# A change to a kernel

A Trainium2 kernel in Tile for eight cores. Each change is traced through the code before it is run; then its result is given, and at the end why.

## The inputs

From the reference program:

~~~python
kernel_name = 'mk_prb_d2_jaxref_r8_00fd4c'
~~~

The reference program's inputs, by name, type and shape, before any split over the cores:

~~~text
L0_attn_query: bfloat16 [2, 512, 256]
L0_attn_w_q: bfloat16 [256, 2048]
L0_attn_b_q: bfloat16 [2048]
L0_attn_w_k: bfloat16 [256, 2048]
L0_attn_b_k: bfloat16 [2048]
L0_attn_w_v: bfloat16 [256, 2048]
L0_attn_b_v: bfloat16 [2048]
L0_attn_w_o: bfloat16 [2048, 256]
L0_attn_b_o: bfloat16 [256]
L0_ffn_sim_matrix: bfloat16 [256, 32]
L0_ffn_gates: bfloat16 [32]
L0_ffn_w_q: bfloat16 [32, 64, 256]
L0_ffn_w_k: bfloat16 [32, 64, 256]
L0_ffn_w_v: bfloat16 [32, 64, 256]
L0_ffn_o_weights: bfloat16 [32, 64, 256]
L1_attn_Wq: bfloat16 [256, 256]
L1_attn_bq: bfloat16 [256]
L1_attn_Wk: bfloat16 [256, 256]
L1_attn_bk: bfloat16 [256]
L1_attn_Wv: bfloat16 [256, 256]
L1_attn_bv: bfloat16 [256]
L1_attn_Wo: bfloat16 [256, 256]
L1_attn_bo: bfloat16 [256]
L1_ffn_gate_weight: bfloat16 [8, 256]
L1_ffn_gate_up_proj: bfloat16 [8, 1024, 256]
L1_ffn_down_proj: bfloat16 [8, 256, 512]
~~~

## The kernel

This version passes the check below.

~~~python
import math
from contextlib import ExitStack, nullcontext
import ml_dtypes
import numpy as np
import concourse.bass as bass
import concourse.tile as tile
from concourse import mybir
from concourse.libnrt import (
    PhysicalAddress,
    get_dma_mask_from_physical,
    logical_to_physical_core_id,
)
BF = mybir.dt.bfloat16
F32 = mybir.dt.float32
U32 = mybir.dt.uint32
POOL = mybir.EngineType.Pool
ALU = mybir.AluOpType
ACTF = mybir.ActivationFunctionType
AX = mybir.AxisListType
NEG = -1e30
C8 = ("core_a", "core_b", "hbm")
C4 = ("core_b", "hbm")
def input_shard_spec():
    return {
        "L0_attn_query": ("core_a", None, None),
        "L0_attn_w_q": (None, C4),
        "L0_attn_b_q": (C4,),
        "L0_attn_w_k": (None, C4),
        "L0_attn_b_k": (C4,),
        "L0_attn_w_v": (None, C4),
        "L0_attn_b_v": (C4,),
        "L0_attn_w_o": (C4, None),
        "L1_ffn_gate_up_proj": (C8, None, None),
        "L1_ffn_down_proj": (C8, None, None),
    }
def _peers(arm):
    base = arm.logical - arm.logical % 8
    res = []
    for r in range(8):
        ph = logical_to_physical_core_id(base + r, arm.node_id_4)
        res.append((PhysicalAddress.from_phys(ph), get_dma_mask_from_physical(arm.pa.phys, ph)))
    return res
def _pick(masks, per):
    taken = 0
    res = [0] * len(masks)
    for k in sorted(range(len(masks)), key=lambda i: bin(masks[i]).count("1")):
        free = [e for e in range(16) if (masks[k] >> e) & 1 and not (taken >> e) & 1][:per]
        assert len(free) == per, (masks, per)
        res[k] = sum(1 << e for e in free)
        taken |= res[k]
    return res
def _consts():
    p = np.arange(128)
    ident = np.eye(128, dtype=np.float32)
    maskd = np.where(p[None, :] > p[:, None], NEG, 0.0).astype(np.float32)
    id2 = (p[:, None] % 64 == np.arange(64)[None, :]).astype(np.float32)
    id32 = (p[:, None] % 32 == np.arange(32)[None, :]).astype(np.float32)
    hm = (p[:, None] // 32 == (np.arange(64) // 16)[None, :]).astype(np.float32)
    blk4 = 0.25 * (p[:, None] // 16 == np.arange(4)[None, :]).astype(np.float32)
    cb = np.concatenate([ident, maskd, id2, id32, hm, blk4], axis=1).astype(ml_dtypes.bfloat16)
    inde = (p[:, None] // 4 == np.arange(32)[None, :]).astype(np.float32)
    tri = (np.arange(32)[None, :] < p[:, None] // 4).astype(np.float32)
    rm = (p[:, None] % 4 == np.arange(4)[None, :]).astype(np.float32)
    iota8 = np.tile(np.arange(8, dtype=np.float32)[None, :], (128, 1))
    par = 0.5 * np.stack([p < 64, p >= 64], axis=1).astype(np.float32)
    id33 = (p[:, None] == np.arange(33)[None, :]).astype(np.float32)
    cf = np.concatenate([inde, tri, rm, iota8, par, id33], axis=1).astype(np.float32)
    c = np.arange(224)
    maske = np.where(c[None, :] - 96 > (p % 32)[:, None], NEG, 0.0).astype(ml_dtypes.bfloat16)
    start = 2 ** (-2 ** (-(math.log2(16) - 3)))
    sl = np.array([start * start**i for i in range(16)], dtype=np.float32)
    parts = []
    rem = sl.astype(np.float64)
    for _ in range(3):
        s = rem.astype(np.float32).astype(ml_dtypes.bfloat16).astype(np.float64)
        parts.append(s)
        rem = rem - s
    qrow = np.zeros((6, 4, 4, 4, 32))
    for k in range(3):
        for g in range(4):
            for h in range(4):
                qrow[k, g, :, h, :] = parts[k][4 * g + h]
                qrow[3 + k, g, :, h, :] = parts[k][4 * g + h]
    krow = np.zeros((6, 2, 4, 2, 4, 32))
    for r in range(4):
        for n in range(4):
            pos = 128 * n + 32 * r + np.arange(32) - 511
            a = -256.0 * ((-pos) // 256)
            krow[0:3, n // 2, :, n % 2, r, :] = a
            krow[3:6, n // 2, :, n % 2, r, :] = pos - a
    qk = np.stack([qrow.reshape(6, 2048), krow.reshape(6, 2048)], axis=1).astype(ml_dtypes.bfloat16)
    return cb, cf, maske, qk
def kernel(tc, ins, outs):
    nc = tc.nc
    PE, ACT, DVE, GP, SP = nc.tensor, nc.scalar, nc.vector, nc.gpsimd, nc.sync
    ET = mybir.EngineType
    I = ins
    x = I["L0_attn_query"]
    out = outs[0]
    cb_np, cf_np, me_np, qk_np = _consts()
    cb_d = nc.inline_tensor(cb_np, name="cbd")
    cf_d = nc.inline_tensor(cf_np, name="cfd")
    me_d = nc.inline_tensor(me_np, name="med")
    qk_d = nc.inline_tensor(qk_np, name="qkd")
    XNS = 2200
    SC0 = 1.0 / math.sqrt(128.0)
    with (
        tc.sbuf_pool(name="sb", bufs=1) as sb,
        tc.sbuf_pool(name="wk", bufs=3) as wk,
        tc.psum_pool(name="psA", bufs=2) as psA,
        tc.psum_pool(name="psB", bufs=2) as psB,
        tc.psum_pool(name="psC", bufs=4) as psC,
        tc.manual_schedule(engines={ET.SP}),
    ):
        def T(shape, dt, name):
            return sb.tile(shape, dt, name=name)
        def two(shape, dt, name):
            return [T(shape, dt, name + "ab"[k]) for k in range(2)]
        recv1 = two([128, 2, 256], BF, "recv1")
        XT = two([128, 2, 2, 8, 32], BF, "XT")
        recvK = two([70, 4, 256], BF, "recvK")
        recvV = two([128, 2, 4, 65], BF, "recvV")
        recv3 = two([128, 4, 256], BF, "recv3")
        recv4 = two([64, 8, 256], BF, "recv4")
        xt = T([128, 4, 256], BF, "xt")
        xr = x[0].rearrange("(n p) c -> p n c", p=128)
        SP.dma_start(out=xt[:, 0:2, :], in_=xr[:, 0:2, :])
        ACT.dma_start(out=xt[:, 2:4, :], in_=xr[:, 2:4, :])
        cb = T([128, 420], BF, "cb")
        ACT.dma_start(out=cb[:], in_=cb_d[:, :])
        cf = T([128, 111], F32, "cf")
        brow = T([8, 128], BF, "brow")
        wsb = {}
        for nm in ("q", "k", "v"):
            wsb[nm] = T([128, 2, 512], BF, "w" + nm)
        SP.dma_start(out=wsb["q"][:], in_=I["L0_attn_w_q"].rearrange("(a p) f -> p a f", p=128))
        ACT.dma_start(out=wsb["k"][:], in_=I["L0_attn_w_k"].rearrange("(a p) f -> p a f", p=128))
        SP.dma_start(out=brow[0:4, :], in_=I["L0_attn_b_q"].rearrange("(h d) -> h d", d=128))
        SP.dma_start(out=brow[4:8, :], in_=I["L0_attn_b_v"].rearrange("(h d) -> h d", d=128))
        SP.dma_start(out=wsb["v"][:], in_=I["L0_attn_w_v"].rearrange("(a p) f -> p a f", p=128))
        simb = T([128, 2, 32], BF, "simb")
        SP.dma_start(out=simb[:], in_=I["L0_ffn_sim_matrix"].rearrange("(a p) e -> p a e", p=128))
        SP.dma_start(out=cf[:], in_=cf_d[:, :])
        gatb = T([128, 32], BF, "gatb")
        SP.dma_start(out=gatb[:], in_=I["L0_ffn_gates"].rearrange("(o e) -> o e", o=1).to_broadcast([128, 32]))
        for k in range(2):
            SP.dma_start(out=recvK[k][64:70].rearrange("p a b -> p (a b)"), in_=qk_d[:, 1, 1024 * k:1024 * k + 1024])
        brow1 = T([8, 64], BF, "brow1")
        for k, nm in enumerate(("bq", "bv")):
            SP.dma_start(out=brow1[4 * k:4 * k + 4, :], in_=I["L1_attn_" + nm].rearrange("(h d) -> h d", d=64))
        gw = T([8, 256], BF, "gw")
        SP.dma_start(out=gw[:], in_=I["L1_ffn_gate_weight"][:, :])
        bo = T([1, 2, 256], BF, "bo")
        SP.dma_start(out=bo[:, 0, :], in_=I["L0_attn_b_o"].rearrange("(o c) -> o c", o=1))
        SP.dma_start(out=bo[:, 1, :], in_=I["L1_attn_bo"].rearrange("(o c) -> o c", o=1))
        guT = T([128, 2, 1024], BF, "guT")
        dpT = T([128, 4, 256], BF, "dpT")
        for a in range(2):
            SP.dma_start_transpose(out=guT[:, a, :], in_=I["L1_ffn_gate_up_proj"][0][:, a * 128:(a + 1) * 128])
        for t in range(4):
            SP.dma_start_transpose(out=dpT[:, t, :], in_=I["L1_ffn_down_proj"][0][:, t * 128:(t + 1) * 128])
        wo = T([128, 4, 256], BF, "wo")
        SP.dma_start(out=wo[:], in_=I["L0_attn_w_o"].rearrange("(h p) f -> p h f", p=128))
        fv = T([128, 16, 256], BF, "fv")
        SP.dma_start(out=fv[:], in_=I["L0_ffn_w_v"].rearrange("e (s h) c -> (e s) h c", s=4))
        fo = T([128, 16, 256], BF, "fo")
        SP.dma_start(out=fo[:], in_=I["L0_ffn_o_weights"].rearrange("e (s h) c -> (e s) h c", s=4))
        jsp = SP.partition_id() % 4
        xo = two([64, 256], BF, "xo")
        xv = x[0].rearrange("(n j i) c -> n j i c", n=4, j=4)
        for n in range(4):
            SP.dma_start(out=xo[n // 2][32 * (n % 2):32 * (n % 2) + 32, :], in_=xv[n, bass.ds(jsp, 1)].rearrange("o i c -> (o i) c"))
        w1q = T([128, 2, 320], BF, "w1q")
        w1k = T([128, 2, 256], BF, "w1k")
        w1v = T([128, 2, 256], BF, "w1v")
        wo1 = T([64, 4, 256], BF, "wo1")
        for t, nm in ((w1k, "Wk"), (w1v, "Wv"), (w1q, "Wq")):
            SP.dma_start(out=t[:, :, 0:256], in_=I["L1_attn_" + nm].rearrange("(a p) f -> p a f", p=128))
        SP.dma_start(out=wo1[:], in_=I["L1_attn_Wo"].rearrange("(g p) f -> p g f", p=64))
        Qz = two([70, 4, 256], BF, "Qz")
        qkv = qk_d[:, 0, :].rearrange("p (g n c) -> p g n c", g=4, n=4)
        for k in range(2):
            SP.dma_start(out=Qz[k][64:70].rearrange("p g (n c) -> p g n c", n=2), in_=qkv[:, :, 2 * k:2 * k + 2, :])
        mask1 = T([128, 128], BF, "mask1")
        SP.dma_start(out=mask1[:], in_=me_d[:, bass.ds(96 - 32 * jsp, 128)])
        jdv = DVE.partition_id() % 4
        ident = cb[:, 0:128]
        maskd = cb[:, 128:256]
        id2 = cb[:, 256:320]
        id32 = cb[:, 320:352]
        hmk = cb[:, 352:416]
        blk4 = cb[0:64, 416:420]
        inde = cf[:, 0:32]
        tri = cf[:, 32:64]
        rm = cf[:, 64:68]
        iota8 = cf[:, 68:76]
        par = cf[:, 76:78]
        id33 = cf[0:33, 78:111]
        GP.memset(recv4[0][:], 0)
        warm = T([1, 1], F32, "warm")
        DVE.memset(warm[:], 0.0)
        ACT.activation(out=warm[:], in_=warm[:], func=ACTF.Exp)
        mh = T([128, 2], F32, "mh")
        GP.memset(mh[:], -0.5)
        mo = T([128, 1], F32, "mo")
        GP.memset(mo[:], -1.0)
        onesb = T([128, 128], BF, "onesb")
        DVE.memset(onesb[:], 1.0)
        onesf = T([128, 128], F32, "onesf")
        DVE.memset(onesf[:], 1.0)
        GP.memset(w1q[:, :, 256:320], 0)
        mv0 = T([128, 4, 2], F32, "mv0")
        rs0 = T([128, 4], F32, "rs0")
        xnb = T([128, 4, 256], BF, "xnb")
        xnT = T([128, 2, 512], BF, "xnT")
        def ln0_stats(hf):
            for t in (2 * hf, 2 * hf + 1):
                st = wk.tile([128, 6], F32, name="bnst")
                DVE.bn_stats(out=st[:], in_=xt[:, t, :])
                DVE.bn_aggr(out=mv0[:, t, :], in_=st[:])
            ve = T([128, 2], F32, "ve0%d" % hf)
            DVE.tensor_scalar(out=ve[:], in0=mv0[:, 2 * hf:2 * hf + 2, 1], scalar1=1e-5, scalar2=None, op0=ALU.add)
            GP.tensor_tensor(out=rs0[:, 2 * hf:2 * hf + 2], in0=ve[:], in1=mh[:], op=ALU.pow)
        def ln0_norm(hf):
            for t in (2 * hf, 2 * hf + 1):
                DVE.tensor_scalar(out=xnb[:, t, :], in0=xt[:, t, :], scalar1=mv0[:, t, 0:1], scalar2=rs0[:, t:t + 1], op0=ALU.subtract, op1=ALU.mult)
        def ln0_T(hf):
            pt = psB.tile([128, 2, 256], BF, name="tpb", tag="b")
            for a in range(2):
                for t in range(2):
                    PE.transpose(pt[:, a, t * 128:(t + 1) * 128], xnb[:, 2 * hf + t, a * 128:(a + 1) * 128], ident)
            DVE.tensor_copy(out=xnT[:, :, 256 * hf:256 * hf + 256], in_=pt[:])
        bT = T([128, 8], F32, "bT")
        bqs = T([128, 4], F32, "bqs")
        def bias0():
            pb = psC.tile([128, 8], BF, name="pbias", tag="c")
            PE.transpose(pb[:], brow[:], ident[0:8, 0:8])
            DVE.tensor_copy(out=bT[:], in_=pb[:])
            DVE.tensor_scalar(out=bqs[:], in0=bT[:, 0:4], scalar1=SC0, scalar2=None, op0=ALU.mult)
        qT = T([128, 4, 512], BF, "qT")
        kT = T([128, 4, 512], BF, "kT")
        vv = T([128, 4, 4, 129], BF, "vv")
        GP.memset(vv[:, :, :, 128:129], 1.0)
        def qk_proj(h, hf):
            c0 = 256 * hf
            pq = psC.tile([128, 512], F32, name="pq", tag="c")
            for k, nm in enumerate("qk"):
                for a in range(2):
                    PE.matmul(pq[:, 256 * k:256 * k + 256], lhsT=wsb[nm][:, a, h * 128:(h + 1) * 128], rhs=xnT[:, a, c0:c0 + 256], start=a == 0, stop=a == 1)
            yield
            ACT.activation(out=qT[:, h, c0:c0 + 256], in_=pq[:, 0:256], func=ACTF.Identity, bias=bqs[:, h:h + 1], scale=SC0)
            (DVE.tensor_copy if h % 2 else ACT.copy)(out=kT[:, h, c0:c0 + 256], in_=pq[:, 256:512])
            yield
        def v_proj(t):
            pv = psC.tile([128, 512], F32, name="pv", tag="c")
            for a in range(2):
                PE.matmul(pv[:], lhsT=xnT[:, a, t * 128:(t + 1) * 128], rhs=wsb["v"][:, a, :], start=a == 0, stop=a == 1)
            yield
            dst, src = vv[:, t, :, 0:128], pv[:].rearrange("p (h d) -> p h d", h=4)
            ACT.copy(out=dst, in_=src)
            yield
        OT = two([128, 4, 256], BF, "OT")
        class Unit:
            def mx(self):
                self.nm = wk.tile([128, 1], F32, name="nm", bufs=6)
                DVE.tensor_reduce(out=self.nm[:], in_=self.S[:, 0:self.N], axis=AX.X, op=ALU.max, negate=True)
            def e(self):
                N = self.N
                self.P = wk.tile([128, 512], BF, name="P", bufs=5)
                ACT.activation(out=self.P[:, 0:N], in_=self.S[:, 0:N], func=ACTF.Exp, bias=self.nm[:])
            def t1(self):
                N, pp, eng = self.N, self.pp, self.ev
                self.PT = wk.tile([128, 512], BF, name="PT", bufs=4)
                if eng:
                    ACT.copy(out=self.PT[:, 0:N], in_=pp[:, 0:N])
                else:
                    DVE.tensor_copy(out=self.PT[:, 0:N], in_=pp[:, 0:N])
        pos = {}
        sref = {}
        class U0(Unit):
            ev = 0
            def __init__(self, h, n):
                self.h, self.n, self.N = h, n, 128 * (n + 1)
            def s(self):
                h, n, N = self.h, self.n, self.N
                self.S = psA.tile([128, 512], F32, name="S", tag="a")
                sref[h, n] = PE.matmul(self.S[:, 0:N], lhsT=qT[:, h, n * 128:(n + 1) * 128], rhs=kT[:, h, 0:N], start=True, stop=True)
                PE.matmul(self.S[:, N - 128:N], lhsT=ident, rhs=maskd, start=False, stop=True, skip_group_check=True)
            def t0(self):
                pp = psB.tile([128, 512], BF, name="pp", tag="b")
                for kb in range(self.n + 1):
                    PE.transpose(pp[:, kb * 128:(kb + 1) * 128], self.P[:, kb * 128:(kb + 1) * 128], ident)
                self.pp = pp
            def p(self):
                h, n = self.h, self.n
                n2 = n % 2
                if n2 == 0:
                    pos[0] = psC.tile([128, 2, 129], F32, name="po", tag="c")
                po = pos[0]
                for kb in range(n + 1):
                    PE.matmul(po[:, n2, :], lhsT=self.PT[:, kb * 128:(kb + 1) * 128], rhs=vv[:, kb, h, :], start=kb == 0, stop=kb == n)
                if n2:
                    rr = wk.tile([128, 2], F32, name="rr")
                    DVE.reciprocal(out=rr[:], in_=po[:, :, 128])
                    self.O = wk.tile([128, 2, 128], BF, name="On", bufs=3)
                    if n == 1:
                        DVE.tensor_tensor(out=self.O[:], in0=po[:, :, 0:128], in1=rr[:].unsqueeze(2).to_broadcast([128, 2, 128]), op=ALU.mult)
                    else:
                        for k in range(2):
                            ACT.activation(out=self.O[:, k, :], in_=po[:, k, 0:128], func=ACTF.Copy, scale=rr[:, k:k + 1])
            def q(self):
                h, n = self.h, self.n
                if n % 2:
                    pt = psB.tile([128, 2, 128], BF, name="pot", tag="b")
                    for k in range(2):
                        PE.transpose(pt[:, k, :], self.O[:, k, :], ident)
                    dst = OT[n // 2][:, h, :].rearrange("p (j n i) -> p n j i", n=2, j=4)
                    src = pt[:].rearrange("p n (j i) -> p n j i", j=4)
                    if h % 2:
                        ACT.activation(out=dst, in_=src, func=ACTF.Identity, bias=bT[:, 4 + h:5 + h])
                    else:
                        DVE.tensor_scalar(out=dst, in0=src, scalar1=bT[:, 4 + h:5 + h], scalar2=None, op0=ALU.add)
        wvd = T([128, 2, 64], BF, "wvd")
        wodT = T([128, 2, 64], BF, "wodT")
        wod = T([64, 256], BF, "wod")
        cT = T([64, 128], BF, "cT")
        pool_op = [None]
        def gating():
            yield
            rsp = T([128, 4, 2], BF, "rsp")
            GP.tensor_copy(out=rsp[:, :, 0], in_=rs0[:])
            GP.tensor_tensor(out=rsp[:, :, 1], in0=rs0[:], in1=rsp[:, :, 0], op=ALU.subtract)
            mr = T([128, 4], F32, "mr")
            GP.tensor_tensor(out=mr[:], in0=rs0[:], in1=mv0[:, :, 0], op=ALU.mult)
            mrp = T([128, 4, 2], BF, "mrp")
            GP.tensor_copy(out=mrp[:, :, 0], in_=mr[:])
            GP.tensor_tensor(out=mrp[:, :, 1], in0=mr[:], in1=mrp[:, :, 0], op=ALU.subtract)
            sm = T([128, 2, 33], F32, "sm")
            simf = T([128, 2, 32], F32, "simf")
            GP.tensor_copy(out=simf[:], in_=simb[:])
            GP.tensor_tensor(out=sm[:, :, 0:32], in0=simb[:], in1=simb[:], op=ALU.mult)
            yield
            ps = psC.tile([128, 3, 2], F32, name="psr", tag="c")
            for a in range(2):
                for t in range(4):
                    PE.matmul(ps[:, a, :], lhsT=xt[:, t, a * 128:(a + 1) * 128], rhs=rsp[:, t, :], start=t == 0, stop=t == 3)
            for t in range(4):
                PE.matmul(ps[:, 2, :], lhsT=onesb[:], rhs=mrp[:, t, :], start=t == 0, stop=t == 3)
            yield
            s3 = T([128, 3], F32, "s3")
            DVE.tensor_reduce(out=s3[:], in_=ps[:], axis=AX.X, op=ALU.add)
            sr = T([128, 2], F32, "sr")
            GP.tensor_scalar(out=sr[:], in0=s3[:, 0:2], scalar1=s3[:, 2:3], scalar2=None, op0=ALU.subtract)
            GP.tensor_tensor(out=sm[:, :, 32], in0=sr[:], in1=sr[:], op=ALU.mult)
            srb = T([128, 2, 128], F32, "srb")
            for a in range(2):
                DVE.tensor_scalar(out=srb[:, a, :], in0=onesf[:], scalar1=sr[:, a:a + 1], scalar2=None, op0=ALU.mult)
            yield
            pn = psC.tile([128, 72], F32, name="pn", tag="c")
            for a in range(2):
                PE.matmul(pn[0:33, 64:65], lhsT=sm[:, a, :], rhs=onesf[:, 0:1], start=a == 0, stop=a == 1)
            for a in range(2):
                PE.matmul(pn[:, 0:32], lhsT=srb[:, a, :], rhs=simf[:, a, :], start=a == 0, stop=a == 1)
            yield
            nrm = T([33, 1], F32, "nrm")
            DVE.tensor_copy(out=nrm[:], in_=pn[0:33, 64:65])
            lg = T([128, 32], F32, "lg")
            DVE.tensor_copy(out=lg[:], in_=pn[:, 0:32])
            rn = T([33, 1], F32, "rn")
            GP.tensor_tensor(out=rn[:], in0=nrm[:], in1=mh[0:33, 0:1], op=ALU.pow)
            yield
            th = T([128, 32], F32, "th")
            yield
            ACT.activation(out=th[:], in_=gatb[:], func=ACTF.Tanh, scale=0.5)
            dg = T([33, 33], F32, "dg")
            GP.tensor_scalar(out=dg[:], in0=id33, scalar1=rn[:], scalar2=None, op0=ALU.mult)
            yield
            pr = psC.tile([128, 33], F32, name="prn", tag="c")
            PE.matmul(pr[:], lhsT=onesf[0:33, :], rhs=dg[:], start=True, stop=True)
            yield
            GP.tensor_scalar(out=th[:], in0=th[:], scalar1=0.5, scalar2=0.5, op0=ALU.mult, op1=ALU.add)
            rnb = T([128, 33], F32, "rnb")
            DVE.tensor_copy(out=rnb[:], in_=pr[:])
            tt = lambda o, i0, i1, op: GP.tensor_tensor(out=o, in0=i0, in1=i1, op=op)
            col = lambda nm: T([128, 1], F32, nm)
            GP.tensor_scalar(out=lg[:], in0=lg[:], scalar1=rnb[:, 32:33], scalar2=None, op0=ALU.mult)
            tt(lg[:], lg[:], rnb[:, 0:32], ALU.mult)
            tt(lg[:], lg[:], th[:], ALU.subtract)
            gr = T([128, 32], F32, "gr")
            GP.tensor_scalar(out=gr[:], in0=lg[:], scalar1=0.0, scalar2=None, op0=ALU.max)
            tmp = T([128, 32], F32, "gtmp")
            tt(tmp[:], lg[:], inde, ALU.mult)
            mk = T([128, 32], F32, "mk")
            GP.tensor_scalar(out=mk[:], in0=lg[:], scalar1=0.0, scalar2=None, op0=ALU.is_gt)
            yield
            yield
            nM, lc, ina, gc, ec = col("nM"), col("lc"), col("ina"), col("gc"), col("ec")
            DVE.tensor_reduce(out=nM[:], in_=gr[:], axis=AX.X, op=ALU.max, negate=True)
            DVE.tensor_reduce(out=lc[:], in_=tmp[:], axis=AX.X, op=ALU.add)
            yield
            GP.tensor_scalar(out=gc[:], in0=lc[:], scalar1=0.0, scalar2=None, op0=ALU.max)
            GP.tensor_scalar(out=ina[:], in0=nM[:], scalar1=0.0, scalar2=None, op0=ALU.is_ge)
            cg = T([128, 32], F32, "cg")
            GP.tensor_scalar(out=cg[:], in0=lg[:], scalar1=lc[:], scalar2=None, op0=ALU.is_gt)
            ce = T([128, 32], F32, "ce")
            GP.tensor_scalar(out=ce[:], in0=lg[:], scalar1=lc[:], scalar2=None, op0=ALU.is_equal)
            tt(ce[:], ce[:], tri, ALU.mult)
            tt(cg[:], cg[:], ce[:], ALU.add)
            er = T([128, 32], F32, "er")
            ACT.activation(out=er[:], in_=gr[:], func=ACTF.Exp, bias=nM[:])
            yield
            yield
            ACT.activation(out=ec[:], in_=gc[:], func=ACTF.Exp, bias=nM[:])
            tt(er[:], er[:], mk[:], ALU.mult)
            yield
            rank, dn, fb, mc = col("rank"), col("dn"), col("fb"), col("mc")
            DVE.tensor_reduce(out=rank[:], in_=cg[:], axis=AX.X, op=ALU.add)
            DVE.tensor_reduce(out=dn[:], in_=er[:], axis=AX.X, op=ALU.add)
            yield
            GP.tensor_scalar(out=dn[:], in0=ina[:], scalar1=16.0, scalar2=dn[:], op0=ALU.mult, op1=ALU.add)
            GP.tensor_scalar(out=fb[:], in0=rank[:], scalar1=16.0, scalar2=ina[:], op0=ALU.is_lt, op1=ALU.mult)
            GP.tensor_scalar(out=mc[:], in0=lc[:], scalar1=0.0, scalar2=fb[:], op0=ALU.is_gt, op1=ALU.max)
            yield
            DVE.reciprocal(out=dn[:], in_=dn[:])
            GP.tensor_scalar(out=ec[:], in0=ec[:], scalar1=mc[:], scalar2=dn[:], op0=ALU.mult, op1=ALU.mult)
            R = T([128, 4], BF, "R")
            pool_op[0] = GP.tensor_scalar(out=R[:], in0=rm, scalar1=ec[:], scalar2=None, op0=ALU.mult)
            yield
            xoT = T([128, 2, 4, 32], BF, "xoT")
            while (0, 2) not in sref:
                yield
            for k, (src, dst) in enumerate(((fv, wvd), (fo, wodT))):
                pw = psC.tile([128, 2, 16, 4], F32, name="pw", tag="c")
                for a in range(2):
                    for h in range(16):
                      with (tc.issue_after(sref[(0, 2)].ins) if k == a == h == 0 else nullcontext()):
                        PE.matmul(pw[:, a, h, :], lhsT=src[:, h, a * 128:(a + 1) * 128], rhs=R[:], start=True, stop=True)
                    yield
                    if a == 0:
                        DVE.tensor_copy(
                            out=xoT[:, k, :, :],
                            in_=xnT[:, k, :].rearrange("p (n j i) -> p n j i", n=4, j=4)[:, :, bass.ds(jdv, 1), :].rearrange("p n o i -> p n (o i)"),
                        )
                        yield
                DVE.tensor_copy(out=dst[:].rearrange("p a f -> p (a f)"), in_=pw[:].rearrange("p a h s -> p (a h s)"))
                yield
            pz = psC.tile([64, 256], BF, name="pz", tag="c")
            for a in range(2):
                PE.transpose(pz[:, a * 128:(a + 1) * 128], wodT[:, a, :], ident)
            yield
            DVE.tensor_copy(out=wod[:], in_=pz[:])
            yield
            pc = psC.tile([64, 128], F32, name="pc", tag="c")
            for a in range(2):
                PE.matmul(pc[:], lhsT=wvd[:, a, :], rhs=xoT[:, a, :, :].rearrange("p n i -> p (n i)"), start=a == 0, stop=a == 1)
            yield
            DVE.tensor_copy(out=cT[:], in_=pc[:])
            yield
        gwT = T([128, 2, 8], BF, "gwT")
        bT1 = T([64, 8], F32, "bT1")
        def ffn_prep():
            pgw = psC.tile([128, 32], BF, name="pgw", tag="c")
            for a in range(2):
                PE.transpose(pgw[:, 8 * a:8 * a + 8], gw[:, a * 128:(a + 1) * 128], ident[0:8, 0:8])
            PE.transpose(pgw[0:64, 16:24], brow1[:], ident[0:8, 0:8])
            yield
            DVE.tensor_copy(out=gwT[:].rearrange("p a e -> p (a e)"), in_=pgw[:, 0:16])
            DVE.tensor_copy(out=bT1[:], in_=pgw[0:64, 16:24])
            yield
        part = two([128, 2, 256], BF, "part")
        xT1 = two([128, 2, 64], BF, "xT1")
        for k in range(2):
            GP.memset(recvV[k][:, :, :, 64:65], 1.0)
        ysend = two([128, 4, 256], BF, "ysend")
        fin = two([64, 256], BF, "fin")
        x1 = two([64, 256], F32, "x1")
        OTc = two([64, 4, 64], BF, "OTc")
        Dw = two([128, 4, 64], BF, "Dw")
        cc = s1 = s2 = s3 = s4 = None
        stack = ExitStack()
        def open_collective():
            nonlocal cc, s1, s2, s3, s4
            tc.hold_ready_signals([list(range(8))], pool_op[0].ins)
            cc = stack.enter_context(tc.collective(
                replica_groups=[list(range(8))],
                shared_outs=[t[:] for t in (*recv1, *XT, *recv3, *recv4)],
                sems=8,
            ))
            s1, s2, s3, s4 = (cc.sems[2 * k:2 * k + 2] for k in range(4))
        def arms():
            for arm in tc.SwitchCoreId([POOL], n=256):
                yield arm.logical % 8, _peers(arm)
        def xfer(peer, mask, sem, pieces):
            d = lambda ap: bass.Dst(ap, rid=peer.rid, pnc=peer.pnc, write_sem=sem.sem)
            if len(pieces) == 1:
                return bass.RemoteDMATransfer(dma_engine_mask=mask, srcs=[pieces[0][0]], dsts=[d(pieces[0][1])], alu_op=0)
            return bass.RemoteDMATransfer(dma_engine_mask=mask, pieces=[([s], [d(t)]) for s, t in pieces], alu_op=0)
        last_op = [None]
        xtd_op = [None]
        d2_op = [None]
        def out_proj(hf):
            pp = psC.tile([128, 2, 256], F32, name="ppart", tag="c")
            for jp in range(2):
                for h in range(4):
                    last_op[0] = PE.matmul(pp[:, jp, :], lhsT=OT[hf][:, h, jp * 128:(jp + 1) * 128], rhs=wo[:, h, :], start=h == 0, stop=h == 3)
            yield
            ACT.copy(out=part[hf][:], in_=pp[:])
            for me, pr in arms():
                b, m = me - me % 4, me % 4
                ms = _pick([pr[b + k][1] for k in range(4)], 4)
                cc.remote_dma_fused([
                    xfer(pr[b + k][0], ms[k], s1[hf],
                         [(part[hf][64 * (k % 2):64 * (k % 2) + 64, k // 2, :], recv1[hf][64 * (m % 2):64 * (m % 2) + 64, m // 2, :])])
                    for k in range(4)])
            cc.wait_inc(s1[hf], 16, acquire=[recv1[hf][:]], expected_ns=XNS)
            yield
        stash = [None, None]
        def token_chain(hf, quick):
            px = psB.tile([64, 256], F32, name="px", tag="b")
            PE.matmul(px[:], lhsT=onesb[0:1, 0:64], rhs=bo[:, 0, :], start=True, stop=False)
            PE.matmul(px[:], lhsT=cT[:, 64 * hf:64 * hf + 64], rhs=wod[:], start=False, stop=False)
            for r in range(2):
                PE.matmul(px[:], lhsT=id2, rhs=recv1[hf][:, r, :], start=False, stop=r == 1)
            yield
            DVE.tensor_tensor(out=x1[hf][:], in0=px[:], in1=xo[hf][:], op=ALU.add)
            st = wk.tile([64, 6], F32, name="bnst1")
            DVE.bn_stats(out=st[:], in_=x1[hf][:])
            mv = T([64, 2], F32, "mv1%d" % hf)
            DVE.bn_aggr(out=mv[:], in_=st[:])
            ve = T([64, 1], F32, "ve1%d" % hf)
            DVE.tensor_scalar(out=ve[:], in0=mv[:, 1:2], scalar1=1e-5, scalar2=None, op0=ALU.add)
            rs = T([64, 1], F32, "rs1%d" % hf)
            GP.tensor_tensor(out=rs[:], in0=ve[:], in1=mh[0:64, 0:1], op=ALU.pow)
            if not quick:
                yield
                yield
            xh = wk.tile([64, 256], BF, name="xh", bufs=2)
            DVE.tensor_scalar(out=xh[:], in0=x1[hf][:], scalar1=mv[:, 0:1], scalar2=rs[:], op0=ALU.subtract, op1=ALU.mult)
            yield
            pt = psB.tile([128, 2, 64], BF, name="pt1", tag="b")
            for a in range(2):
                PE.transpose(pt[:, a, :], xh[:, a * 128:(a + 1) * 128], ident[0:64, 0:64])
            yield
            DVE.tensor_copy(out=xT1[hf][:], in_=pt[:])
            xTd = wk.tile([128, 2, 2, 64], BF, name="xTd", bufs=2)
            xtd_op[0] = ACT.copy(out=xTd[:], in_=pt[:].unsqueeze(2).to_broadcast([128, 2, 2, 64]))
            for me, pr in arms():
                ms = _pick([pr[k][1] for k in range(8)], 2)
                cc.remote_dma_fused([xfer(pr[k][0], ms[k], s2[hf], [(xT1[hf][:, a, 32 * n:32 * n + 32], XT[hf][:, a, n, me % 4 + 4 * (me // 4 != k // 4), :]) for a in range(2) for n in range(2)]) for k in range(8)])
            cc.wait_inc(s2[hf], 16, acquire=[XT[hf][:]], expected_ns=XNS)
            yield
            pq = psB.tile([128, 4, 64], F32, name="pq1", tag="b")
            for g in range(4):
                for a in range(2):
                    PE.matmul(pq[:, g, :], lhsT=w1q[:, a, g * 64:g * 64 + 128], rhs=xT1[hf][:, a, :], start=a == 0, stop=a == 1)
            yield
            stash[hf] = mv, rs, xh, xTd
            Q1 = wk.tile([64, 4, 64], BF, name="Q1", bufs=2)
            DVE.tensor_tensor(out=Q1[:], in0=pq[0:64, :, :], in1=bT1[:, 0:4].unsqueeze(2).to_broadcast([64, 4, 64]), op=ALU.add)
            for g in range(4):
                (DVE if g < 2 else GP).tensor_tensor(
                    out=Qz[hf][0:64, g, :].rearrange("p (n h i) -> p n h i", n=2, h=4),
                    in0=Q1[:, g, :].rearrange("p (n i) -> p n i", n=2).unsqueeze(2).to_broadcast([64, 2, 4, 32]),
                    in1=blk4.unsqueeze(1).unsqueeze(3).to_broadcast([64, 2, 4, 32]), op=ALU.mult)
            yield
        def router(hf):
            mv, rs, xh, xTd = stash[hf]
            xf = wk.tile([64, 256], F32, name="xf", bufs=2)
            with (tc.issue_after(d2_op[0].ins) if hf else nullcontext()):
                GP.tensor_scalar(out=xf[:], in0=x1[hf][:], scalar1=mv[:, 0:1], scalar2=rs[:], op0=ALU.subtract, op1=ALU.mult)
            xl = wk.tile([64, 256], BF, name="xl", bufs=2)
            GP.tensor_tensor(out=xl[:], in0=xf[:], in1=xh[:], op=ALU.subtract)
            yield
            yield
            pt2 = psB.tile([128, 2, 64], BF, name="pt2", tag="b")
            for a in range(2):
                PE.transpose(pt2[:, a, :], xl[:, a * 128:(a + 1) * 128], ident[0:64, 0:64])
            yield
            xTl = wk.tile([128, 2, 2, 64], BF, name="xTl", bufs=2)
            DVE.tensor_copy(out=xTl[:], in_=pt2[:].unsqueeze(2).to_broadcast([128, 2, 2, 64]))
            yield
            pr_ = psB.tile([128, 8], F32, name="prt", tag="b")
            for k, src in enumerate((xTd, xTl)):
                for a in range(2):
                    PE.matmul(pr_[:], lhsT=src[:, a, :, :].rearrange("p d t -> p (d t)"), rhs=gwT[:, a, :], start=k == 0 and a == 0, stop=k == 1 and a == 1)
            yield
            nm = lambda s: s + str(hf)
            lr = T([128, 8], F32, nm("lr"))
            DVE.tensor_copy(out=lr[:], in_=pr_[:])
            mx = T([128, 8], F32, nm("mx"))
            DVE.max(out=mx[:], in_=lr[:])
            ix = T([128, 8], U32, nm("ix"))
            DVE.max_index(out=ix[:], in_max=mx[:], in_values=lr[:])
            ixf = T([128, 2], F32, nm("ixf"))
            DVE.tensor_copy(out=ixf[:], in_=ix[:, 0:2])
            dl = T([128, 1], F32, nm("dl"))
            DVE.tensor_tensor(out=dl[:], in0=mx[:, 1:2], in1=mx[:, 0:1], op=ALU.subtract)
            yield
            e2 = T([128, 1], F32, nm("e2"))
            with tc.issue_after(xtd_op[0].ins):
                ACT.activation(out=e2[:], in_=dl[:], func=ACTF.Exp)
            yield
            ww = T([128, 2], F32, nm("ww"))
            d2 = T([128, 1], F32, nm("d2"))
            d2_op[0] = GP.tensor_scalar(out=d2[:], in0=e2[:], scalar1=1.0, scalar2=None, op0=ALU.add)
            GP.tensor_tensor(out=ww[:, 0:1], in0=d2[:], in1=mo[:], op=ALU.pow)
            GP.tensor_tensor(out=ww[:, 1:2], in0=e2[:], in1=ww[:, 0:1], op=ALU.mult)
            o1 = T([128, 4, 2], F32, nm("o1"))
            o1f = o1[:].rearrange("p a b -> p (a b)")
            o2 = T([128, 8], F32, nm("o2"))
            GP.tensor_scalar(out=o1f, in0=iota8, scalar1=ixf[:, 0:1], scalar2=ww[:, 0:1], op0=ALU.is_equal, op1=ALU.mult)
            GP.tensor_scalar(out=o2[:], in0=iota8, scalar1=ixf[:, 1:2], scalar2=ww[:, 1:2], op0=ALU.is_equal, op1=ALU.mult)
            GP.tensor_tensor(out=o1f, in0=o1f, in1=o2[:], op=ALU.add)
            os0 = T([128, 4], F32, nm("os0"))
            GP.tensor_scalar(out=os0[:], in0=o1[:, :, 0], scalar1=par[:, 0:1], scalar2=None, op0=ALU.mult)
            os1 = T([128, 4], F32, nm("os1"))
            GP.tensor_scalar(out=os1[:], in0=o1[:, :, 1], scalar1=par[:, 1:2], scalar2=None, op0=ALU.mult)
            GP.tensor_tensor(out=os1[:], in0=os1[:], in1=os0[:], op=ALU.add)
            for ep in range(4):
                GP.tensor_scalar(out=Dw[hf][:, ep, :], in0=id2, scalar1=os1[:, ep:ep + 1], scalar2=None, op0=ALU.mult)
            yield
        def kv(hf):
            pk = psC.tile([128, 2, 256], F32, name="pk1", tag="c")
            for gp in range(2):
                for a in range(2):
                  with (tc.issue_after(last_op[0].ins) if hf == 0 and gp == a == 0 else nullcontext()):
                    PE.matmul(pk[:, gp, :], lhsT=w1k[:, a, gp * 128:(gp + 1) * 128], rhs=XT[hf][:, a, :, 0:4, :], start=a == 0, stop=a == 1)
            pv = psC.tile([128, 2, 256], F32, name="pv1", tag="c")
            for n in range(2):
                for a in range(2):
                  with (tc.issue_after(last_op[0].ins) if hf == 0 and n == a == 0 else nullcontext()):
                    PE.matmul(pv[:, n, :], lhsT=XT[hf][:, a, n, 0:4, :].rearrange("p r i -> p (r i)"), rhs=w1v[:, a, :], start=a == 0, stop=a == 1)
            yield
            rk = recvK[hf][0:64].rearrange("p (a b) c -> p b a c", b=2)
            for k in range(2):
                (DVE.tensor_copy if k else ACT.copy)(out=rk[:, k], in_=pk[64 * k:64 * k + 64])
            ACT.copy(out=recvV[hf][:, :, :, 0:64], in_=pv[:].rearrange("p n (g d) -> p n g d", g=4))
            yield
        def ffn1(hf):
            hT = wk.tile([128, 4, 512], BF, name="hT", bufs=2)
            for it in range(4):
                pgt = psC.tile([128, 512], F32, name="pgt", tag="c")
                with (tc.issue_after(last_op[0].ins) if hf == 0 and it == 0 else nullcontext()):
                  for a in range(2):
                    PE.matmul(pgt[:], lhsT=guT[:, a, it * 128:(it + 1) * 128], rhs=XT[hf][:, a].rearrange("p n s i -> p s n i"), start=a == 0, stop=a == 1)
                put = psC.tile([128, 512], F32, name="put", tag="c")
                for a in range(2):
                    PE.matmul(put[:], lhsT=guT[:, a, 512 + it * 128:512 + (it + 1) * 128], rhs=XT[hf][:, a].rearrange("p n s i -> p s n i"), start=a == 0, stop=a == 1)
                yield
                th = wk.tile([128, 512], BF, name="th", bufs=3)
                ACT.activation(out=th[:], in_=pgt[:], func=ACTF.Tanh, scale=0.5)
                sg = wk.tile([128, 512], BF, name="sg", bufs=3)
                DVE.scalar_tensor_tensor(out=sg[:], in0=th[:], scalar=1.0, in1=pgt[:], op0=ALU.add, op1=ALU.mult)
                DVE.tensor_tensor(out=hT[:, it, :], in0=put[:], in1=sg[:], op=ALU.mult)
                yield
            for rp in range(2):
                py = psC.tile([128, 2, 256], F32, name="py", tag="c")
                for r in range(2):
                    for it in range(4):
                        PE.matmul(py[:, r, :], lhsT=hT[:, it, (2 * rp + r) * 128:(2 * rp + r + 1) * 128], rhs=dpT[:, it, :], start=it == 0, stop=it == 3)
                yield
                ACT.copy(out=ysend[hf][:, 2 * rp:2 * rp + 2, :], in_=py[:])
                if rp == 0:
                    yield
            for me, pr in arms():
                ms = _pick([pr[k][1] for k in range(8)], 2)
                cc.remote_dma_fused([
                    xfer(pr[k][0], ms[k], s3[hf],
                         [(ysend[hf][64 * (k % 2):64 * (k % 2) + 64, (k % 4) // 2 + 2 * (k // 4 != me // 4), :], recv3[hf][64 * (me % 2):64 * (me % 2) + 64, me // 2, :])])
                    for k in range(8)])
            cc.wait_inc(s3[hf], 16, acquire=[recv3[hf][:]], expected_ns=XNS)
            yield
        class U1(Unit):
            @property
            def ev(self):
                return 1
            def __init__(self, g, n):
                self.g, self.n, self.N = g, n, 128 * (n + 1)
            def s(self):
                g, n, N = self.g, self.n, self.N
                hf, n2 = n // 2, n % 2
                self.S = psA.tile([128, 512], F32, name="S1", tag="a")
                for k in range(hf + 1):
                    c1 = 256 if k < hf else N
                    PE.matmul(self.S[:, 256 * k:c1], lhsT=Qz[hf][:, g, n2 * 128:(n2 + 1) * 128], rhs=recvK[k][:, g, 0:c1 - 256 * k], start=True, stop=True)
                PE.matmul(self.S[:, N - 128:N], lhsT=ident, rhs=mask1[:], start=False, stop=True, skip_group_check=True)
            def t0(self):
                pp = psB.tile([128, 512], BF, name="pp1", tag="b")
                for kb in range(self.n + 1):
                    PE.transpose(pp[:, kb * 128:(kb + 1) * 128], self.P[:, kb * 128:(kb + 1) * 128], ident)
                self.pp = pp
            def p(self):
                g, n = self.g, self.n
                hf, n2 = n // 2, n % 2
                if n2 == 0:
                    pos[4] = psC.tile([128, 2, 65], F32, name="po1", tag="c")
                po = pos[4]
                for kb in range(n + 1):
                    PE.matmul(po[:, n2, :], lhsT=self.PT[:, kb * 128:(kb + 1) * 128], rhs=recvV[kb // 2][:, kb % 2, g, :], start=kb == 0, stop=kb == n)
                if n2:
                    rr = wk.tile([128, 2], F32, name="rr1")
                    DVE.reciprocal(out=rr[:], in_=po[:, :, 64])
                    self.O = wk.tile([128, 2, 64], BF, name="Om")
                    for k in range(2):
                        DVE.scalar_tensor_tensor(out=self.O[:, k, :], in0=po[:, k, 0:64], scalar=rr[:, k:k + 1], in1=hmk, op0=ALU.mult, op1=ALU.mult)
            def q(self):
                g, n = self.g, self.n
                if n % 2:
                    pcm = psB.tile([64, 64], F32, name="pcm", tag="b")
                    for k in range(2):
                        PE.matmul(pcm[:, 32 * k:32 * k + 32], lhsT=self.O[:, k, :], rhs=id32, start=True, stop=True)
                    ACT.activation(out=OTc[n // 2][:, g, :], in_=pcm[:], func=ACTF.Identity, bias=bT1[:, 4 + g:5 + g])
        def final(hf):
            pf = psC.tile([64, 256], F32, name="pf", tag="c")
            PE.matmul(pf[:], lhsT=onesb[0:1, 0:64], rhs=bo[:, 1, :], start=True, stop=False)
            for e in range(4):
                PE.matmul(pf[:], lhsT=Dw[hf][:, e, :], rhs=recv3[hf][:, e, :], start=False, stop=False)
            for g in range(4):
                PE.matmul(pf[:], lhsT=OTc[hf][:, g, :], rhs=wo1[:, g, :], start=False, stop=g == 3)
            yield
            DVE.tensor_tensor(out=fin[hf][:], in0=pf[:], in1=x1[hf][:], op=ALU.add)
            for me, pr in arms():
                cc.remote_dma_fused([xfer(pr[0][0], pr[0][1], s4[hf], [(fin[hf][:, :], recv4[hf][:, me, :])])])
                if me == 0:
                    cc.wait_inc(s4[hf], 96, acquire=[recv4[hf][:]], expected_ns=XNS)
            for a in range(2):
                for n in range(2):
                    (ACT if a and hf else SP).dma_start(
                        out=out[a].rearrange("(n j i) c -> n i j c", n=4, j=4)[2 * hf + n],
                        in_=recv4[hf][32 * n:32 * n + 32, 4 * a:4 * a + 4, :])
            yield
        with tc.manual_schedule(engines={ET.PE, ET.DVE, ET.Pool}):
            wz = T([128, 512], BF, "wz")
            DVE.memset(wz[:], 0)
            DVE.memset(recv4[1][:], 0)
            pz = psC.tile([128, 512], F32, name="warm", tag="c")
            for k in range(10):
                PE.matmul(pz[:], lhsT=wz[:, 0:128], rhs=wz[:], start=True, stop=True)
            ln0_stats(0)
            ln0_stats(1)
            ln0_norm(0)
            ln0_norm(1)
            ln0_T(0)
            bias0()
            for _ in qk_proj(0, 0):
                pass
            ln0_T(1)
        units = [U0(h, n) for h in range(4) for n in (0, 1)] + [U0(h, n) for h in range(4) for n in (2, 3)]
        units += [None] * 5
        units += [U1(g, n) for g in range(4) for n in (0, 1)] + [U1(g, n) for g in range(4) for n in (2, 3)]
        tasks = []
        def call(f, *a):
            def g():
                f(*a)
                yield
            return g()
        def qkv_rest():
            yield from qk_proj(1, 0)
            yield from v_proj(0)
            yield from qk_proj(2, 0)
            yield from v_proj(1)
            yield from qk_proj(3, 0)
            yield from v_proj(2)
            yield from qk_proj(0, 1)
            yield from v_proj(3)
            for h in (1, 2, 3):
                yield from qk_proj(h, 1)
        at = {
            0: [("qkv", ()), ("gating", ())],
            10: [("prep", ())],
            12: [("op", (0,))],
            15: [("tok", (0, False))],
            20: [("op", (1,)), ("kv", (0,))],
            21: [("ffn", (0,))],
            24: [("rt", (0,))],
            23: [("tok", (1, False))],
            27: [("kv", (1,))],
            28: [("ffn", (1,))],
            29: [("rt", (1,))],
            34: [("fin", (0,))],
            41: [("fin", (1,))],
        }
        L = len(units)
        total = L + 4
        def stage(k, nm):
            if 0 <= k < L and units[k] is not None:
                getattr(units[k], nm)()
        opened = []
        def step():
            for t in list(tasks):
                try:
                    next(t)
                except StopIteration:
                    tasks.remove(t)
        r = 0
        while r < total or tasks or r <= max(at):
            for f, a in at.get(r, ()):
                fn = dict(qkv=qkv_rest, gating=gating, prep=ffn_prep, op=out_proj, tok=token_chain, kv=kv, rt=router, ffn=ffn1, fin=final, open=open_collective)[f]
                tasks.append(call(fn, *a) if f == "open" else fn(*a))
            step()
            if pool_op[0] is not None and not opened:
                open_collective()
                opened.append(1)
            stage(r - 1, "mx")
            stage(r - 1, "e")
            stage(r - 3, "p")
            stage(r - 4, "q")
            stage(r, "s")
            stage(r - 2, "t0")
            step()
            stage(r - 2, "t1")
            r += 1
        stack.close()
~~~

## The check

Each version is built for the chip and then run in the instruction-level simulator with its race detector on. The run must end, and the outputs must be finite and agree with the reference within bounds. A version can fail by a data race, a semaphore race, a deadlock, NaN or inf, wrong values, a read of memory that it has not written, or a refusal by the build. The simulator fills memory that was never written with NaN and refuses most reads of bytes that still belong to an earlier tile. Tile gives a tile its slot at its first write; tiles of one tag take their slots in the order in which the code first writes them, while other ready work may be reordered; a deadlock over slots is found when the kernel is built.

## Change 1, to the kernel above

~~~diff
--- before.py
+++ after.py
@@ -427,13 +427,13 @@
             pool_op[0] = GP.tensor_scalar(out=R[:], in0=rm, scalar1=ec[:], scalar2=None, op0=ALU.mult)
             yield
             xoT = T([128, 2, 4, 32], BF, "xoT")
-            while (0, 2) not in sref:
+            while (1, 2) not in sref:
                 yield
             for k, (src, dst) in enumerate(((fv, wvd), (fo, wodT))):
                 pw = psC.tile([128, 2, 16, 4], F32, name="pw", tag="c")
                 for a in range(2):
                     for h in range(16):
-                      with (tc.issue_after(sref[(0, 2)].ins) if k == a == h == 0 else nullcontext()):
+                      with (tc.issue_after(sref[(1, 2)].ins) if k == a == h == 0 else nullcontext()):
                         PE.matmul(pw[:, a, h, :], lhsT=src[:, h, a * 128:(a + 1) * 128], rhs=R[:], start=True, stop=True)
                     yield
                     if a == 0:
~~~

### Trace

1. The diff, in order.
   - Hunk line 1: the key polled by gating's `while ... not in sref` changes from (0, 2) to (1, 2). This moves the point in the code's order at which gating goes on. Touched downstream: tags "c" (pw, pz, pc), and xoT, wvd, wodT, wod, cT.
   - Hunk line 2: the `tc.issue_after` anchor of the first pw matmul becomes `sref[(1, 2)].ins`. No buffer, shape or semaphore changes.

2. When is each key set? `units` starts with h 0..3 with n in (0, 1), indices 0 to 7, and then h 0..3 with n in (2, 3): (0,2) is 8, (0,3) is 9, (1,2) is 10. `stage(r, "s")` runs between the two `step()` calls of round r. So (0,2) is set mid-round 8 and (1,2) mid-round 10. The anchor exists whenever the loop exits, so the lookup raises no KeyError. Both are PE instructions traced earlier, so the added edge points backwards and no cycle comes from it.

3. When does gating reach the poll? It starts at round 0 and is resumed twice a round: resume k falls in round (k-1)//2, first step (a) if k is odd, second step (b) if even. Yields before the poll: opening 1, after `sm` 2, psr 3, srb 4, pn 5, rn 6, `th` tile 7, dg 8, prn 9, the pair after mk 10 and 11, after `lc` 12, the pair after `er` 13 and 14, after `ec` 15, rank/dn 16, mc 17, R 18. So resume 19, round 9a, meets the poll. `pool_op[0]` is set on resume 18 (8b), before the poll, so the opening of the collective is unchanged.

4. Original timetable. At 9a (0,2) is already present. Resume 19: k=0, a=0 matmuls; 20: xoT copy; 21: a=1 matmuls; 22: copy to wvd; 23 to 26: the same for k=1; 27: pz; 28: wod copy; 29: pc; 30: cT copy. Resume 30 is round 14b.

5. New timetable. Resumes 19 (9a), 20 (9b) and 21 (10a) yield, because (1,2) appears only after 10a. Resume 22 (10b) does the k=0, a=0 matmuls. Everything shifts by three: wvd copy 25, wodT copy 29 (14a), pz 30 (14b), wod copy 31 (15a), pc 32 (15b), cT copy 33 (16a).

6. Who reads wod and cT? `at[15]` holds `("tok", (0, False))`, appended before the first `step()` of round 15. The first resume of token_chain has no yield before `PE.matmul(px[:], lhsT=cT[:, 64 * hf:64 * hf + 64], rhs=wod[:], ...)`. That read is therefore traced in 15a. Gating stands earlier in `tasks`, so within 15a the wod copy precedes the read: wod is satisfied by one place in the list.

7. Is cT satisfied? Its only writer is `DVE.tensor_copy(out=cT[:], in_=pc[:])`, traced at 16a, two resumes after the read at 15a. cT is a single `T([64, 128], BF, "cT")` with no memset or DMA into it. Dependencies are tracked from access history in code order, so the matmul gets no RAW edge to the later copy; the copy becomes a later writer. A tile gets its slot at its first write, and no write exists yet at the read. The read is of bytes never written, on every schedule.

8. Could token_chain be delayed elsewhere? `_` loops and `open_collective` do not hold it; rounds advance by `r += 1` regardless of gating. out_proj(0) at round 12 and its wait on s1[0] hold the machine, but not the code order. Nothing closes the question.

9. Remaining place, tag "c" with four slots: gating's pw, pz and pc each have their evacuation traced within one or two resumes, and no tile is held longer than before. The shift alone shows no slot cycle. The second half, token_chain(1) at round 23, reads cT after 16a and is sound.

10. Weighing: the certain fault is the read of cT by px for hf=0 before any write. Race and semaphore findings do not arise ahead of it, and NaN would only be its consequence. The build might report the unallocated tile in another form, but its nature is a read of unwritten memory. The forecast is failure by that read.

Verdict before the run: it reads memory that it has not written, or goes out of bounds (chance of passing: 3 in 100).

### Result

The version read memory that it had not written, or went out of bounds.

~~~text
concourse.bass_interp.WorkerFailure: Worker process crashed during simulation: 1 (exit code 1), 2 (exit code 1), 3 (exit code 1), 4 (exit code 1), 5 (exit code 1), 6 (exit code 1), 7 (exit code 1), 8 (exit code 1)
Worker 1 raised RuntimeError: Attempt to read data for sbuf tensor cT_219 (id: 63) accessed memory that's uninitialized
(The other workers' errors are in this exception's `raised`, and on stderr.)
~~~

## Trying a fix

Steps 5 to 7 found it: Worker 1's `cT_219` is the `cT` that px reads at 15a, before the copy at 16a. A repair must trace that copy first; starting `tok` for half 0 at round 16 does so and keeps the new anchor.

~~~diff
--- before.py
+++ after.py
@@ -770,5 +770,5 @@
             10: [("prep", ())],
             12: [("op", (0,))],
-            15: [("tok", (0, False))],
+            16: [("tok", (0, False))],
             20: [("op", (1,)), ("kv", (0,))],
             21: [("ffn", (0,))],
~~~

At 16a gating stands before `tok` in `tasks`, so resume 33 traces the `cT` copy before px reads it. The half-0 send moves to 18b and `Qz[0]` to 19b, still ahead of kv at 20a and the first U1 scores at 21. The new risk is the two slots of tag "b": px, pt1 and pq1 now meet other pot and pp tiles, but each is evacuated without needing a later one, so a slot deadlock looks unlikely. Chance of passing: 93 in 100.

The patched version passed the check.

The pass confirms the cure: gating's last copy and the first px read both fall at 16a, and gating stands earlier in `tasks`. Tag "b" met no slot deadlock. The patched version was not run on a chip. It keeps both changed lines; in the code's order the half-0 send moves from 17b to 18b. Dropping two of gating's yields after the poll would be another, untried repair.

## Why change 1 failed

Tile derives dependencies from the code's order, so a matmul that is traced before a tile's only writer has no write of that tile to wait for, and the later copy waits behind the read. Before the change, the poll on (0, 2) was met without waiting, which put the copy at 14b, ahead of the read at 15a.

On a chip (not run) the matmul would take whatever bytes lie there into px for hf=0, so outputs would likely be wrong.

The trace in hindsight. The forecast was right, and steps 5 to 7 decided it; recounted, their numbers hold.

Two side claims are false. Step 9 says that gating's pw, pz and pc "each have their evacuation traced within one or two resumes"; pw is first written at resume 22 and copied out at 25, three resumes later (pz and pc take one). The conclusion there, no slot cycle, did not decide the case, and the patched version, which keeps that shift on tag "c", was built and passed. Step 8 says that out_proj(0)'s wait on s1[0] holds the machine; `cc.wait_inc` without `block_collective=True` only declares the count and holds no engine, and this core's later reads and writes of `recv1[0]` wait for it. Step 8's conclusion, that the code order is not delayed, stands.

The result settles step 10's doubt about the form: the build accepted the kernel and the simulator refused the read. None of the deciding steps rested on unprinted lines.

To carry over. When a change delays a generator's resume point in a kernel whose dependencies follow the code's order, recount the resumes to each write that other code reads, and compare with the round and list position of that write's first reader.
